# A change to a kernel

A Trainium2 kernel in Tile for eight cores. Each change is traced through the code before it is run; then its result is given, and at the end why.

## The inputs

From the reference program:

~~~python
kernel_name = 'mk_seq_preln_d2_jaxref_r4_528761'
~~~

The reference program's inputs, by name, type and shape, before any split over the cores:

~~~text
L0_attn_x: bfloat16 [4, 2048, 256]
L0_attn_qkv_w: bfloat16 [768, 256]
L0_attn_qkv_b: bfloat16 [768]
L0_attn_proj_w: bfloat16 [256, 256]
L0_attn_proj_b: bfloat16 [256]
L0_attn_projection_matrix: bfloat16 [64, 16]
L0_ffn_ln_gamma: bfloat16 [256]
L0_ffn_ln_beta: bfloat16 [256]
L0_ffn_mu: bfloat16 [256, 16, 16]
L0_ffn_scale: bfloat16 [1]
L0_ffn_w1: bfloat16 [16, 256, 64]
L0_ffn_b1: bfloat16 [16, 64]
L0_ffn_w2: bfloat16 [16, 64, 256]
L0_ffn_b2: bfloat16 [16, 256]
L1_attn_Wq: bfloat16 [256, 256]
L1_attn_Wk: bfloat16 [256, 256]
L1_attn_Wv: bfloat16 [256, 256]
L1_attn_Wo: bfloat16 [256, 256]
L1_ffn_router_w: bfloat16 [32, 256]
L1_ffn_expert_weights: bfloat16 [32, 256, 256]
~~~

## The kernel

This version passes the check below.

~~~python
import numpy as np
import concourse.bass as bass
from concourse import mybir
from concourse.libnrt import PhysicalAddress
from concourse.kernels.custom_comms.operand import DstId, remote_transfer
from concourse.kernels.custom_comms.subchip_allgather import plan
BF = mybir.dt.bfloat16
F32 = mybir.dt.float32
U32 = mybir.dt.uint32
AF = mybir.ActivationFunctionType
ALU = mybir.AluOpType
AX = mybir.AxisListType
PSUM = bass.MemoryType.PSUM
DRAM = bass.MemoryType.DRAM
GROUPS = [list(range(8))]
def input_shard_spec():
    return {
        "L0_attn_x": (("core_a", "core_b"), None, None),
        "L1_attn_Wq": ("hbm", None),
        "L1_attn_Wk": ("hbm", None),
        "L1_attn_Wv": ("hbm", None),
    }
def _tables():
    inv = 1.0 / (np.float32(10000.0) ** (np.arange(0, 16, 2, dtype=np.float32) / np.float32(16)))
    ang = np.arange(2048, dtype=np.float32)[None, :] * inv.astype(np.float32)[:, None]
    cos = np.repeat(np.cos(ang), 2, axis=0)
    sin = np.repeat(np.sin(ang), 2, axis=0)
    cs = np.concatenate([cos, sin], 0).astype(np.float32)
    p = np.arange(128)
    misc = np.zeros((128, 128 + 128 + 8 + 34 + 32), np.float32)
    misc[:, 0:128] = np.eye(128)
    misc[:, 128:256] = (p[:, None] // 32 == p[None, :] // 32) & (p[:, None] % 16 == p[None, :] % 16)
    misc[:, 256:264] = p[:, None] // 16 == np.arange(8)[None, :]
    misc[:, 264:298] = p[:, None] // 64 == np.arange(34)[None, :] // 17
    misc[:, 298:330] = np.arange(32)[None, :]
    return cs, misc
def kernel(tc, ins, outs):
    nc = tc.nc
    V, S, P, G = nc.vector, nc.scalar, nc.tensor, nc.gpsimd
    out = outs[0]
    cs_np, misc_np = _tables()
    cs_d = nc.inline_tensor(cs_np, name="cs_tab")
    misc_d = nc.inline_tensor(misc_np, name="misc_tab")
    rank_h = nc.sync.partition_id() % 2
    def pair_send(cc, sem, src, dst):
        for arm in tc.SwitchCoreId([mybir.EngineType.Pool], n=128):
            me = plan(2, arm.node_id_4 & 1)[arm.pa.phys]
            tr = []
            for dr, w in enumerate(me.writes):
                pa = PhysicalAddress.from_phys(w.dst)
                tr.append(remote_transfer(
                    dst_ids=[DstId(rid=pa.rid, pnc=pa.pnc)], dma_engine_mask=w.engines,
                    remote_sem=sem.sem, src=src(me.rank, dr), dst=dst(me.rank)))
            cc.remote_dma_fused(tr)
    from contextlib import ExitStack
    with ExitStack() as top:
        cst = top.enter_context(tc.tile_pool(name="cst", bufs=1))
        big = top.enter_context(tc.tile_pool(name="big", bufs=1))
        drm = top.enter_context(tc.tile_pool(name="drm", bufs=2, space=DRAM))
        st12 = ExitStack()
        b1 = st12.enter_context(tc.tile_pool(name="b1", bufs=1))
        wk = st12.enter_context(tc.tile_pool(name="wk", bufs=3))
        kvp_ = big.tile([128, 2, 272], F32, name="kvpeer")
        dsp = big.tile([128, 2, 2, 257], F32, name="dsp")
        yall = big.tile([128, 2, 4, 2, 256], BF, name="yall")
        x1 = big.tile([128, 8, 256], F32, name="x1")
        V1 = big.tile([128, 16, 8, 32], BF, name="V1")
        misc = cst.tile([128, 330], F32, name="misc")
        nc.scalar.dma_start(out=misc[:], in_=misc_d[:, :])
        wA = b1.tile([128, 6, 256], BF, name="wA")
        nc.scalar.dma_start(out=wA[:], in_=ins["L0_attn_qkv_w"][:, :].rearrange("(c p) d -> p c d", p=128))
        pm8 = b1.tile([64, 8, 16], BF, name="pm8")
        nc.scalar.dma_start(out=pm8[:], in_=ins["L0_attn_projection_matrix"][:, :].unsqueeze(1).to_broadcast([64, 8, 16]))
        bqc = b1.tile([128, 6], BF, name="bqc")
        nc.scalar.dma_start(out=bqc[:], in_=ins["L0_attn_qkv_b"][:].rearrange("(c p) -> p c", p=128))
        xb = b1.tile([128, 4, 2, 256], BF, name="xb")
        xs = ins["L0_attn_x"][0, :, :]
        xv = xs.rearrange("(i h s p) d -> h i p s d", i=4, h=2, s=2, p=128)
        xv2 = xs.rearrange("(i s h p) d -> h i p s d", i=4, h=2, s=2, p=128)
        for i in range(4):
            v_ = xv2 if i == 3 else xv
            nc.sync.dma_start(out=xb[:, i], in_=v_[bass.ds(rank_h, 1), i].rearrange("o p s d -> (o p) s d"))
        wP = b1.tile([128, 2, 256], BF, name="wP")
        nc.sync.dma_start(out=wP[:], in_=ins["L0_attn_proj_w"][:, :].rearrange("(c p) d -> p c d", p=128))
        muw = b1.tile([128, 2, 256], BF, name="muw")
        nc.sync.dma_start(out=muw[:], in_=ins["L0_ffn_mu"][:, :, :].rearrange("(c p) e s -> p c (e s)", p=128))
        bpr = b1.tile([128, 256], BF, name="bpr")
        V.memset(bpr[:], 0.0)
        nc.sync.dma_start(out=bpr[0:1, :], in_=ins["L0_attn_proj_b"][:].rearrange("(o d) -> o d", o=1))
        gam = b1.tile([128, 2, 256], BF, name="gam")
        bet = b1.tile([128, 2, 256], BF, name="bet")
        for nm, dst in (("gamma", gam), ("beta", bet)):
            for s_ in range(2):
                nc.sync.dma_start(out=dst[:, s_, :], in_=ins["L0_ffn_ln_" + nm][:].partition_broadcast(128))
        scl = b1.tile([128, 1], BF, name="scl")
        nc.sync.dma_start(out=scl[:], in_=ins["L0_ffn_scale"][:].partition_broadcast(128))
        wqkv1 = b1.tile([128, 3, 256], BF, name="wqkv1")
        for c, nm in enumerate(("Wq", "Wk", "Wv")):
            nc.sync.dma_start(out=wqkv1[:, c], in_=ins["L1_attn_" + nm][:, :])
        wO = b1.tile([128, 2, 256], BF, name="wO")
        nc.sync.dma_start(out=wO[:], in_=ins["L1_attn_Wo"][:, :].rearrange("(c p) d -> p c d", p=128))
        rwn = b1.tile([32, 256], BF, name="rwn")
        nc.sync.dma_start(out=rwn[:], in_=ins["L1_ffn_router_w"][:, :])
        b1n = b1.tile([16, 64], BF, name="b1n")
        nc.sync.dma_start(out=b1n[:], in_=ins["L0_ffn_b1"][:, :])
        b2n = b1.tile([16, 256], BF, name="b2n")
        nc.sync.dma_start(out=b2n[:], in_=ins["L0_ffn_b2"][:, :])
        w1 = b1.tile([128, 2, 16, 64], BF, name="w1")
        for c in range(2):
            nc.sync.dma_start(out=w1[:, c], in_=ins["L0_ffn_w1"][:, 128 * c : 128 * c + 128, :].rearrange("e p h -> p e h"))
        w2 = b1.tile([64, 16, 256], BF, name="w2")
        nc.sync.dma_start(out=w2[:], in_=ins["L0_ffn_w2"][:, :, :].rearrange("e p d -> p e d"))
        cs = cst.tile([128, 2048], F32, name="cs")
        for j in range(4):
            nc.sync.dma_start(out=cs[32 * j : 32 * j + 32, :], in_=cs_d[:, :])
        idb = cst.tile([128, 128], BF, name="idb")
        V.tensor_copy(idb[:], misc[:, 0:128])
        dup = cst.tile([128, 128], BF, name="dup")
        G.tensor_copy(dup[:], misc[:, 128:256])
        ones = cst.tile([128, 128], BF, name="ones")
        V.memset(ones[:], 1.0)
        hm = misc[:, 256:264]
        pmask = misc[:, 264:298]
        iota = misc[:, 298:330]
        mhalf = cst.tile([128, 8], F32, name="mhalf")
        V.memset(mhalf[:], -0.5)
        G.memset(V1[:], 1.0)
        BD = b1.tile([128, 8, 64], BF, name="BD")
        WT = b1.tile([128, 2, 6, 128], BF, name="WT")
        WpT = b1.tile([128, 2, 256], BF, name="WpT")
        mun = b1.tile([128, 2, 256], BF, name="mun")
        b1T = b1.tile([64, 16], F32, name="b1T")
        b2T = b1.tile([128, 2, 16], F32, name="b2T")
        WqT = cst.tile([128, 2, 2, 128], BF, name="WqT")
        WkT = cst.tile([128, 2, 2, 128], BF, name="WkT")
        Wv1T = cst.tile([128, 2, 128], BF, name="Wv1T")
        WoT = cst.tile([128, 2, 256], BF, name="WoT")
        rwT = cst.tile([128, 2, 32], BF, name="rwT")
        def rstd(o, v, eps, scale=None):
            n = v.shape[-1]
            t = wk.tile([128, 8], F32, tag="rst", name="rst")
            if scale is None:
                V.tensor_scalar(t[:, 0:n], v, eps, None, ALU.add)
            else:
                V.tensor_scalar(t[:, 0:n], v, scale, eps, ALU.mult, ALU.add)
            G.tensor_tensor(o, t[:, 0:n], mhalf[:, 0:n], ALU.pow)
        def stats(src, mv):
            st = wk.tile([128, 6], F32, tag="st", name="bnst")
            V.bn_stats(st[:], src)
            V.bn_aggr(mv, st[:])
        def ln1(i):
            mv = wk.tile([128, 2, 2], F32, tag="mv", name="mv1")
            for s in range(2):
                stats(xb[:, i, s], mv[:, s])
            rs = wk.tile([128, 2], F32, tag="rs", name="rs1")
            rstd(rs[:], mv[:, :, 1], 1e-5)
            y = wk.tile([128, 2, 256], BF, tag="y", name="y1")
            for s in range(2):
                V.tensor_scalar(y[:, s], xb[:, i, s], mv[:, s, 0:1], rs[:, s : s + 1], ALU.subtract, ALU.mult)
            V.memset(y[:, :, 0:1], 1.0)
            return y
        ys = {0: ln1(0)}
        wS = b1.tile([128, 6, 256], BF, name="wS")
        for c in range(6):
            w0 = wk.tile([128, 1], F32, tag="w0", name="w0")
            V.tensor_copy(w0[:], wA[:, c, 0:1])
            V.tensor_scalar(wS[:, c], wA[:, c], w0[:], None, ALU.subtract)
            V.tensor_copy(wS[:, c, 0:1], bqc[:, c : c + 1])
        with tc.tile_pool(name="ps0", bufs=2, space=PSUM) as ps0:
            pmT = ps0.tile([128, 64], BF, tag="t", name="pmT", bufs=4)
            P.transpose(pmT[:], pm8[:].rearrange("p h j -> p (h j)"), idb[0:64, 0:64])
            pmS = b1.tile([128, 64], F32, name="pmS")
            S.mul(pmS[:], pmT[:], 0.25)
            V.tensor_tensor(BD[:], pmS[:].unsqueeze(1).to_broadcast([128, 8, 64]), hm.unsqueeze(2).to_broadcast([128, 8, 64]), ALU.mult)
            bd = BD[:].rearrange("p h m -> p (h m)")
            for c3 in (1, 2, 0):
                for kc in range(2):
                    t = ps0.tile([128, 2, 128], BF, tag="t", name="trp", bufs=4)
                    for c in range(2):
                        P.transpose(t[:, c], wS[:, 2 * c3 + c, 128 * kc : 128 * kc + 128], idb[:])
                    (S.copy if kc else V.tensor_copy)(WT[:, kc, 2 * c3 : 2 * c3 + 2], t[:])
        xT = b1.tile([128, 2, 1024], BF, name="xT")
        eqT = b1.tile([128, 8, 1024], BF, name="eqT")
        mq = b1.tile([128, 8, 16], F32, name="mq")
        mke = b1.tile([128, 8, 16], F32, name="mke")
        gq = b1.tile([128, 8, 16], F32, name="gq")
        kT = b1.tile([128, 2, 1024], BF, name="kT")
        qT = b1.tile([128, 2, 1024], BF, name="qT")
        kvm = b1.tile([128, 272], F32, name="kvm")
        KV = b1.tile([128, 8, 34], BF, name="KV")
        S1 = b1.tile([128, 16, 17], F32, name="S1")
        yT = b1.tile([128, 4, 2, 256], BF, name="yT")
        dsm = b1.tile([128, 2, 257], F32, name="dsm")
        ccm = tc.collective(replica_groups=GROUPS, shared_outs=[kvp_[:], dsp[:], yall[:]], sems=6, alternate_barrier_sems=True)
        cc = st12.enter_context(ccm)
        with tc.tile_pool(name="ps1", bufs=1, space=PSUM) as ps1:
            def ct(shape, dt, name):
                return ps1.tile(shape, dt, tag="c", name=name, bufs=6)
            kv = ps1.tile([128, 272], F32, tag="kv", name="kv")
            sv = ps1.tile([128, 2], F32, tag="sv", name="sv")
            for i in range(4):
                if i < 3:
                    ys[i + 1] = ln1(i + 1)
                y = ys[i]
                tp = ct([128, 2, 2, 128], BF, "tp1")
                for s in range(2):
                    for kc in range(2):
                        P.transpose(tp[:, kc, s], y[:, s, 128 * kc : 128 * kc + 128], idb[:])
                        P.matmul(sv[:, kc : kc + 1], y[:, s, 128 * kc : 128 * kc + 128], ones[:, 0:1], start=(i == 0 and s == 0 and kc == 0), stop=(i == 3 and s == 1), skip_group_check=True)
                ch = slice(256 * i, 256 * i + 256)
                S.copy(xT[:, :, ch], tp[:].rearrange("p k s q -> p k (s q)"))
                for qk, dst in ((1, kT), (0, qT)):
                    pr = ct([128, 2, 256], F32, "pr")
                    for c in range(2):
                        for kc in range(2):
                            P.matmul(pr[:, c], WT[:, kc, 2 * qk + c], xT[:, kc, ch], start=kc == 0, stop=kc == 1)
                    S.copy(dst[:, :, ch], pr[:])
                for s in range(2):
                    t = 2 * i + s
                    tk = slice(128 * t, 128 * t + 128)
                    vps = ct([128, 256], F32, "vps")
                    for kc in range(2):
                        P.matmul(vps[:], xT[:, kc, tk], WT[:, kc, 4:6].rearrange("p c o -> p (c o)"), start=kc == 0, stop=kc == 1)
                    ek = wk.tile([128, 1024], BF, tag="ek", name="ek")
                    for c in range(2):
                        cp = ct([128, 512], F32, "cp")
                        P.matmul(cp[:], kT[:, c, tk], bd, start=True, stop=True)
                        S.activation(ek[:, 512 * c : 512 * c + 512], cp[:], AF.Exp)
                    e3 = ek[:].rearrange("p (h m) -> p h m", m=64)
                    mh = wk.tile([128, 16, 32], BF, tag="mh", name="mh")
                    V.tensor_tensor(mh[:], e3[:, :, 0:32], e3[:, :, 32:64], ALU.max)
                    V.tensor_tensor(mh[:, :, 0:16], mh[:, :, 0:16], mh[:, :, 16:32], ALU.max)
                    V.tensor_reduce(mke[:, t], mh[:, :, 0:16], AX.X, ALU.max)
                    rk = wk.tile([128, 16], F32, tag="rk", name="rk")
                    V.reciprocal(rk[:], mke[:, t])
                    vh = vps[:].rearrange("p (h v) -> p h v", v=16)
                    vp = wk.tile([128, 16, 17], BF, tag="vp", name="vp")
                    G.tensor_scalar(vp[:, :, 16], rk[:], 0.125, 0.0, ALU.mult, ALU.add)
                    V.scalar_tensor_tensor(vp[:, :, 0:16], vh, 0.125, rk[:].unsqueeze(2).to_broadcast([128, 16, 16]), ALU.mult, ALU.mult)
                    for p in range(8):
                        P.matmul(kv[:, 34 * p : 34 * p + 34], ek[:, 128 * p : 128 * p + 128], vp[:, 2 * p : 2 * p + 2].rearrange("p h v -> p (h v)"), start=(t == 0 and p == 0), stop=t == 7, skip_group_check=True)
            ysb = wk.tile([128, 2, 128], BF, name="ysb", bufs=1)
            V.tensor_copy(ysb[:], sv[:].unsqueeze(2).to_broadcast([128, 2, 128]))
            svp = ct([128, 256], F32, "svp")
            for kc in range(2):
                P.matmul(svp[:], ysb[:, kc], WT[:, kc, 4:6].rearrange("p c o -> p (c o)"), start=kc == 0, stop=kc == 1)
            svs = wk.tile([128, 16, 17], F32, name="svs", bufs=1)
            V.memset(svs[:, :, 16], 1024e-6)
            S.mul(svs[:, :, 0:16], svp[:].rearrange("p (h v) -> p h v", v=16), 1e-6)
            V.tensor_tensor(kvm[:], svs[:].rearrange("p h v -> p (h v)"), kv[:], ALU.add)
            pair_send(cc, cc.sems[0], lambda r, dr: kvm[:], lambda r: kvp_[:, r])
            cc.wait_inc(cc.sems[0], 16, acquire=[kvp_[:]])
            def transp(dst, src, n_in):
                n_out = dst.shape[0]
                t = ct([128, len(src), 128], BF, "trp")
                for c, s_ in enumerate(src):
                    P.transpose(t[0:n_out, c, 0:n_in], s_, idb[0:n_in, 0:n_in])
                S.copy(dst, t[0:n_out, :, 0:n_in])
            def weights():
                musq = b1.tile([128, 2, 256], BF, name="musq")
                G.tensor_tensor(musq[:], muw[:], muw[:], ALU.mult)
                for kc in range(2):
                    transp(WpT[:, kc].rearrange("p (c o) -> p c o", c=2), [wP[:, c, 128 * kc : 128 * kc + 128] for c in range(2)], 128)
                yield
                mn = ct([128, 2], F32, "mn")
                for hf in range(2):
                    for kc in range(2):
                        P.matmul(mn[:, hf : hf + 1], musq[:, kc, 128 * hf : 128 * hf + 128], ones[:, 0:1], start=kc == 0, stop=kc == 1)
                mr = b1.tile([128, 2], F32, name="mr")
                V.tensor_scalar(mr[:], mn[:], 1e-24, None, ALU.max)
                mrr = b1.tile([128, 2], F32, name="mrr")
                G.tensor_tensor(mrr[:], mr[:], mhalf[:, 0:2], ALU.pow)
                dgh = b1.tile([128, 2, 2, 128], BF, name="dgh")
                for hf in range(2):
                    G.tensor_tensor(dgh[:, hf, 0], idb[:], mrr[:, hf : hf + 1].to_broadcast([128, 128]), ALU.mult)
                yield
                for hf in range(2):
                    V.scalar_tensor_tensor(dgh[:, hf, 1], idb[:], mrr[:, hf : hf + 1], dgh[:, hf, 0], ALU.mult, ALU.subtract)
                yield
                rb = ct([128, 2, 128], F32, "rb")
                for hf in range(2):
                    for l in range(2):
                        P.matmul(rb[:, hf], ones[:], dgh[:, hf, l], start=l == 0, stop=l == 1)
                for kc in range(2):
                    V.tensor_tensor(mun[:, kc], muw[:, kc], rb[:].rearrange("p a b -> p (a b)"), ALU.mult)
                yield
                transp(Wv1T[:], [wqkv1[:, 2, 128 * kc : 128 * kc + 128] for kc in range(2)], 128)
                for kc in range(2):
                    transp(WoT[:, kc].rearrange("p (c o) -> p c o", c=2), [wO[:, c, 128 * kc : 128 * kc + 128] for c in range(2)], 128)
                yield
                transp(b1T[:].unsqueeze(1), [b1n[:]], 16)
                transp(b2T[:], [b2n[:, 128 * kc : 128 * kc + 128] for kc in range(2)], 16)
                transp(rwT[:], [rwn[:, 128 * kc : 128 * kc + 128] for kc in range(2)], 32)
                yield
                for wi, dst in ((0, WqT), (1, WkT)):
                    t = ct([128, 2, 128], BF, "trq")
                    for kc in range(2):
                        P.transpose(t[:, kc], wqkv1[:, wi, 128 * kc : 128 * kc + 128], idb[:])
                    s3 = t[:].rearrange("p k (h i two) -> p (k h) i two", h=8, two=2)
                    dv = dst[:].rearrange("p k g (j r) -> p (k g j) r", r=32)
                    S.copy(dv[:, :, 0:16], t[:].rearrange("p k (h r) -> p (k h) r", h=8))
                    dr = dv[:, :, 16:32].rearrange("p h (i two) -> p h i two", two=2)
                    S.mul(dr[:, :, :, 0], s3[:, :, :, 1], -1.0)
                    S.copy(dr[:, :, :, 1], s3[:, :, :, 0])
                    yield
            wgen = weights()
            def finish_kv():
                kvs = b1.tile([128, 272], F32, name="kvs")
                V.tensor_tensor(kvs[:], kvp_[:, 0], kvp_[:, 1], ALU.add)
                V.tensor_tensor(KV[:], kvs[:].rearrange("p (a b) -> p a b", b=34), pmask.unsqueeze(1).to_broadcast([128, 8, 34]), ALU.mult)
                sp = ct([128, 272], F32, "sps")
                P.matmul(sp[:], ones[:], KV[:].rearrange("p a b -> p (a b)"), start=True, stop=True)
                V.tensor_copy(S1[:].rearrange("p a b -> p (a b)"), sp[:])
                V.tensor_scalar(S1[:, :, 16:17], S1[:, :, 16:17], 1.0, None, ALU.add)
            for t in range(8):
                next(wgen, None)
                if t == 4:
                    finish_kv()
                tk = slice(128 * t, 128 * t + 128)
                for c in range(2):
                    cp = ct([128, 512], F32, "cp")
                    P.matmul(cp[:], qT[:, c, tk], bd, start=True, stop=True)
                    V.tensor_reduce(mq[:, t, 8 * c : 8 * c + 8], cp[:].rearrange("p (h m) -> p h m", m=64), AX.X, ALU.max)
                for p2 in range(2):
                    p, th = (t % 4) * 2 + p2, t // 4
                    cp = ct([128, 512], F32, "cpq")
                    P.matmul(cp[:], BD[:, 2 * (p % 4) : 2 * (p % 4) + 2].rearrange("p h m -> p (h m)"), qT[:, p // 4, 512 * th : 512 * th + 512], start=True, stop=True)
                    S.activation(eqT[:, p, 512 * th : 512 * th + 512], cp[:], AF.Exp)
                if t % 4 == 3:
                    S.activation(gq[:, t - 3 : t + 1], mq[:, t - 3 : t + 1], AF.Exp)
                    G.tensor_scalar(gq[:, t - 3 : t + 1], gq[:, t - 3 : t + 1], 8e-6, 0.0, ALU.mult, ALU.add)
            xn = b1.tile([128, 8, 257], BF, name="xn")
            G.memset(xn[:, :, 256:257], 1.0)
            ET = b1.tile([128, 2, 8, 128], BF, name="ET")
            rsum = cst.tile([128, 8], F32, name="rsum")
            sclf = cst.tile([128, 1], F32, name="sclf")
            V.tensor_copy(sclf[:], scl[:])
        with tc.tile_pool(name="ps2", bufs=1, space=PSUM) as ps2:
            dps = [ps2.tile([128, 257], F32, name=f"dps{hf}") for hf in range(2)]
            def tokens_a(i):
                tmp = wk.tile([128, 2, 16, 17], F32, tag="tmp", name="tmp", bufs=2)
                for s in range(2):
                    G.tensor_tensor(tmp[:, s], S1[:], gq[:, 2 * i + s].unsqueeze(2).to_broadcast([128, 16, 17]), ALU.mult)
                nm = wk.tile([128, 2, 16, 17], F32, tag="nm", name="nm", bufs=2)
                for s in range(2):
                    t = 2 * i + s
                    op = ps2.tile([128, 272], F32, tag="o", name="op", bufs=2)
                    for p in range(8):
                        P.matmul(op[:, 34 * p : 34 * p + 34], eqT[:, p, 128 * t : 128 * t + 128], KV[:, p], start=True, stop=True)
                    V.tensor_tensor(nm[:, s], op[:].rearrange("p (h v) -> p h v", v=17), tmp[:, s], ALU.add)
                rd = wk.tile([128, 2, 16], F32, tag="rd", name="rd")
                V.reciprocal(rd[:], nm[:, :, :, 16])
                at = wk.tile([128, 2, 16, 16], BF, tag="at", name="at")
                for s in range(2):
                    V.tensor_tensor(at[:, s], nm[:, s, :, 0:16], rd[:, s].unsqueeze(2).to_broadcast([128, 16, 16]), ALU.mult)
                tp = ps2.tile([128, 2, 2, 128], BF, tag="tp", name="tp2", bufs=2)
                for s in range(2):
                    for kc in range(2):
                        P.transpose(tp[:, s, kc], at[:, s].rearrange("p h v -> p (h v)")[:, 128 * kc : 128 * kc + 128], idb[:])
                aT = wk.tile([128, 2, 2, 128], BF, tag="aT", name="aT", bufs=2)
                S.copy(aT[:], tp[:])
                pp = ps2.tile([128, 2, 256], F32, tag="pp", name="pp", bufs=2)
                for s in range(2):
                    for kc in range(2):
                        P.matmul(pp[:, s], aT[:, s, kc], WpT[:, kc], start=kc == 0, stop=False)
                    P.matmul(pp[:, s], ones[:], bpr[:], start=False, stop=True)
                V.tensor_tensor(x1[:, 2 * i : 2 * i + 2], pp[:], xb[:, i], ALU.add)
                mv = wk.tile([128, 2, 2], F32, tag="mv", name="mv2")
                for s in range(2):
                    stats(x1[:, 2 * i + s], mv[:, s])
                rs = wk.tile([128, 2], F32, tag="rs", name="rs2")
                rstd(rs[:], mv[:, :, 1], 1e-10, 1.0 + 1e-5)
                xg = wk.tile([128, 2, 256], BF, tag="xg", name="xg", bufs=2)
                for s in range(2):
                    V.tensor_scalar(xg[:, s], x1[:, 2 * i + s], mv[:, s, 0:1], rs[:, s : s + 1], ALU.subtract, ALU.mult)
                V.tensor_tensor(xg[:], xg[:], gam[:], ALU.mult)
                V.tensor_tensor(xn[:, 2 * i : 2 * i + 2, 0:256], xg[:], bet[:], ALU.add)
            def tokens_b(i):
                n2 = wk.tile([128, 2], F32, tag="n2", name="n2")
                for s in range(2):
                    sq = wk.tile([128, 256], BF, tag="sq", name="sq", bufs=2)
                    S.activation(sq[:], xn[:, 2 * i + s, 0:256], AF.Square, accum_out=n2[:, s : s + 1])
                V.tensor_scalar(n2[:], n2[:], 1e-24, None, ALU.max)
                rn = wk.tile([128, 2], F32, tag="rn", name="rn")
                G.tensor_tensor(rn[:], n2[:], mhalf[:, 0:2], ALU.pow)
                G.tensor_tensor(rn[:], rn[:], sclf[:].to_broadcast([128, 2]), ALU.mult)
                tp = ps2.tile([128, 2, 2, 128], BF, tag="tp", name="tp3", bufs=2)
                for s in range(2):
                    for kc in range(2):
                        P.transpose(tp[:, s, kc], xn[:, 2 * i + s, 128 * kc : 128 * kc + 128], idb[:])
                xnT = wk.tile([128, 2, 2, 128], BF, tag="xnT", name="xnT", bufs=2)
                S.copy(xnT[:], tp[:])
                lp = ps2.tile([128, 2, 256], F32, tag="pp", name="lp", bufs=2)
                for s in range(2):
                    for kc in range(2):
                        P.matmul(lp[:, s], xnT[:, s, kc], mun[:, kc], start=kc == 0, stop=kc == 1)
                E_ = wk.tile([128, 2, 256], BF, tag="E", name="E_", bufs=2)
                for s in range(2):
                    S.activation(E_[:, s], lp[:, s], AF.Exp, scale=rn[:, s : s + 1], accum_out=rsum[:, 2 * i + s : 2 * i + s + 1])
                return E_
            def tokens_c(i, E_):
                for s in range(2):
                    t = 2 * i + s
                    for hf in range(2):
                        P.matmul(dps[hf][:], E_[:, s, 128 * hf : 128 * hf + 128], xn[:, t], start=t == 0, stop=t == 7)
            def tokens_d(i, E_):
                tp = ps2.tile([128, 2, 2, 128], BF, tag="tp", name="tp4", bufs=2)
                for hf in range(2):
                    for s in range(2):
                        P.transpose(tp[:, hf, s], E_[:, s, 128 * hf : 128 * hf + 128], idb[:])
                S.copy(ET[:, :, 2 * i : 2 * i + 2], tp[:])
            Es = {}
            for op_ in "a0 a1 b0 a2 c0 d0 b1 a3 c1 d1 b2 c2 d2 b3 c3".split():
                i = int(op_[1])
                if op_[0] == "a":
                    tokens_a(i)
                elif op_[0] == "b":
                    Es[i] = tokens_b(i)
                elif op_[0] == "c":
                    tokens_c(i, Es[i])
                else:
                    tokens_d(i, Es[i])
            for hf in range(2):
                (S.copy if hf else V.tensor_copy)(dsm[:, hf], dps[hf][:])
            pair_send(cc, cc.sems[1], lambda r, dr: dsm[:], lambda r: dsp[:, r])
            cc.wait_inc(cc.sems[1], 16, acquire=[dsp[:]])
            tokens_d(3, Es[3])
            V.reciprocal(rsum[:], rsum[:])
            gd = wk.tile([128, 1], F32, name="gd", bufs=1)
            S.activation(gd[:], rsum[:, 7:8], AF.Gelu)
            dsum = wk.tile([128, 2, 257], F32, name="dsum", bufs=1)
            V.tensor_tensor(dsum[:], dsp[:, 0], dsp[:, 1], ALU.add)
            dr_ = wk.tile([128, 2], F32, name="dr_", bufs=1)
            V.reciprocal(dr_[:], dsum[:, :, 256])
            si = wk.tile([128, 2, 256], BF, name="si", bufs=1)
            for hf in range(2):
                V.tensor_scalar(si[:, hf], dsum[:, hf, 0:256], dr_[:, hf : hf + 1], None, ALU.mult)
            siT = wk.tile([128, 2, 256], BF, name="siT", bufs=1)
            for kc in range(2):
                tp = ps2.tile([128, 2, 128], BF, tag="tp", name="tp5", bufs=2)
                for hf in range(2):
                    P.transpose(tp[:, hf], si[:, hf, 128 * kc : 128 * kc + 128], idb[:])
                (S.copy if kc else V.tensor_copy)(siT[:, kc], tp[:].rearrange("p a b -> p (a b)"))
            hp = ps2.tile([64, 256], F32, tag="pp", name="hp", bufs=2)
            for e in range(16):
                for kc in range(2):
                    P.matmul(hp[:, 16 * e : 16 * e + 16], w1[:, kc, e], siT[:, kc, 16 * e : 16 * e + 16], start=kc == 0, stop=kc == 1)
            h1 = wk.tile([64, 16, 16], F32, name="h1", bufs=1)
            V.tensor_tensor(h1[:], hp[:].rearrange("p (e s) -> p e s", s=16), b1T[:].unsqueeze(2).to_broadcast([64, 16, 16]), ALU.add)
            hg = wk.tile([64, 256], BF, name="hg", bufs=1)
            S.activation(hg[:], h1[:].rearrange("p e s -> p (e s)"), AF.Gelu)
            so_p = ps2.tile([128, 2, 256], F32, tag="o", name="so_p", bufs=2)
            for e in range(16):
                for kc in range(2):
                    P.matmul(so_p[:, kc, 16 * e : 16 * e + 16], w2[:, e, 128 * kc : 128 * kc + 128], hg[:, 16 * e : 16 * e + 16], start=True, stop=True)
            soT = wk.tile([128, 2, 256], BF, name="soT", bufs=1)
            for kc in range(2):
                V.tensor_tensor(soT[:, kc].rearrange("p (e s) -> p e s", s=16), so_p[:, kc].rearrange("p (e s) -> p e s", s=16), b2T[:, kc].unsqueeze(2).to_broadcast([128, 16, 16]), ALU.add)
            so = wk.tile([128, 2, 256], BF, name="so", bufs=1)
            for hf in range(2):
                tp = ps2.tile([128, 2, 128], BF, tag="tp", name="tp6", bufs=2)
                for kc in range(2):
                    P.transpose(tp[:, kc], soT[:, kc, 128 * hf : 128 * hf + 128], idb[:])
                S.copy(so[:, hf], tp[:].rearrange("p a b -> p (a b)"))
            gd2 = wk.tile([128, 1], F32, name="gd2", bufs=1)
            S.activation(gd2[:], so[:, 0, 0:1], AF.Exp)
            mv = wk.tile([128, 8, 2], F32, name="mv3", bufs=1)
            rs = wk.tile([128, 8], F32, name="rs3", bufs=1)
            for i in range(4):
                for t in (2 * i, 2 * i + 1):
                    cb_ = ps2.tile([128, 256], F32, tag=("pp", "o")[t % 2], name="cmb", bufs=2)
                    for hf in range(2):
                        P.matmul(cb_[:], ET[:, hf, t], so[:, hf], start=hf == 0, stop=hf == 1)
                    V.scalar_tensor_tensor(x1[:, t], cb_[:], rsum[:, t : t + 1], x1[:, t], ALU.mult, ALU.add)
                    stats(x1[:, t], mv[:, t])
                t2 = slice(2 * i, 2 * i + 2)
                rstd(rs[:, t2], mv[:, t2, 1], 1e-5)
            for i in range(4):
                t2 = slice(2 * i, 2 * i + 2)
                tp = ps2.tile([128, 2, 2, 128], BF, tag="tp", name="tp7", bufs=2)
                y = wk.tile([128, 2, 256], BF, tag="y3", name="y3", bufs=2)
                for s in range(2):
                    t = 2 * i + s
                    V.tensor_scalar(y[:, s], x1[:, t], mv[:, t, 0:1], rs[:, t : t + 1], ALU.subtract, ALU.mult)
                    for kc in range(2):
                        P.transpose(tp[:, kc, s], y[:, s, 128 * kc : 128 * kc + 128], idb[:])
                S.copy(yT[:, i], tp[:].rearrange("p k s q -> p k (s q)"))
                pair_send(cc, cc.sems[2 + i], lambda r, dr, i=i: yT[:, i], lambda r, i=i: yall[:, r, i])
                cc.wait_inc(cc.sems[2 + i], 16, acquire=[yall[:, :, i]])
        st12.close()
        st3 = top
        wk = st3.enter_context(tc.tile_pool(name="wk3", bufs=2))
        b3 = st3.enter_context(tc.tile_pool(name="b3", bufs=1))
        psS = st3.enter_context(tc.tile_pool(name="psS", bufs=2, space=PSUM))
        psO = st3.enter_context(tc.tile_pool(name="psO", bufs=1, space=PSUM))
        psA = st3.enter_context(tc.tile_pool(name="psA", bufs=1, space=PSUM))
        psM = st3.enter_context(tc.tile_pool(name="psM", bufs=2, space=PSUM))
        pP = st3.enter_context(tc.tile_pool(name="pP", bufs=6))
        UN = [(0, 0, 512), (1, 0, 512), (2, 0, 512), (3, 0, 256), (3, 256, 256)]
        Q2 = b3.tile([128, 2, 2048], BF, name="Q2")
        K2 = b3.tile([128, 2, 2048], BF, name="K2")
        ew = b3.tile([128, 2, 32, 256], BF, name="ew")
        for c in range(2):
            for q in range(2):
                nc.sync.dma_start(out=ew[:, c, 16 * q : 16 * q + 16], in_=ins["L1_ffn_expert_weights"][16 * q : 16 * q + 16, 128 * c : 128 * c + 128, :].rearrange("e p d -> p e d"))
        oall = [b3.tile([128, 2, u[2] // 256, 128], BF, name=f"oall{k}") for k, u in enumerate(UN)]
        land = [b3.tile([128, 8, u[2] // 256, 256], BF, name=f"land{k}") for k, u in enumerate(UN)]
        cc = st3.enter_context(tc.collective(replica_groups=GROUPS, shared_outs=[o[:] for o in oall] + [l[:] for l in land], sems=10, alternate_barrier_sems=True))
        def yrhs(qi, kc):
            if qi == 3:
                return yall[:, :, qi, kc, :].rearrange("p h (s q) -> p s h q", s=2)
            return yall[:, :, qi, kc, :]
        def proj_items(qi):
            sl = slice(512 * qi, 512 * qi + 512)
            for g in range(2):
                kp = psM.tile([128, 512], F32, tag="m", name="kp")
                for kc in range(2):
                    P.matmul(kp[:], WkT[:, kc, g], yrhs(qi, kc), start=kc == 0, stop=kc == 1)
                km = wk.tile([128, 512], BF, tag="km", name="km")
                V.tensor_tensor(km[:], kp[:], cs[:, sl], ALU.mult)
                yield 500
                qp = psM.tile([128, 512], F32, tag="m", name="qp")
                for kc in range(2):
                    P.matmul(qp[:], WqT[:, kc, g], yrhs(qi, kc), start=kc == 0, stop=kc == 1)
                V.tensor_tensor(Q2[:, g, sl], qp[:], cs[:, sl], ALU.mult)
                k2 = psM.tile([128, 512], F32, tag="m", name="k2")
                P.matmul(k2[:], dup[:], km[:], start=True, stop=True)
                V.tensor_copy(K2[:, g, sl], k2[:])
                yield 750
            vp4 = psM.tile([128, 4, 128], F32, tag="m", name="vp4")
            for kb in range(4):
                h_, s_ = (kb % 2, kb // 2) if qi == 3 else (kb // 2, kb % 2)
                for kc in range(2):
                    P.matmul(vp4[:, kb], yall[:, h_, qi, kc, 128 * s_ : 128 * s_ + 128], Wv1T[:, kc], start=kc == 0, stop=kc == 1)
            V.tensor_copy(V1[:, 4 * qi : 4 * qi + 4, :, 0:16], vp4[:].rearrange("p k (h v) -> p k h v", v=16))
            yield 550
        st = {}
        def moe_prep(k):
            ci, q0, nq = UN[k]
            ns = nq // 256
            s0 = q0 // 256
            ts = [2 * ci + s0 + s for s in range(ns)]
            y4T = wk.tile([128, 2, 128 * ns], BF, tag=f"y4T{ns}", name="y4T")
            wT = wk.tile([32, 128 * ns], BF, tag=f"wT{ns}", name="wT")
            tp = psM.tile([128, ns, 2, 128], BF, tag="m", name="tp8")
            for s in range(ns):
                for kc in range(2):
                    P.transpose(tp[:, s, kc], oall[k][:, kc, s, :], idb[:])
            oT = wk.tile([128, ns, 2, 128], BF, tag="oT", name="oT")
            V.tensor_copy(oT[:], tp[:])
            yield -900
            ap_ = psM.tile([128, ns, 256], F32, tag="m", name="ap_")
            for s in range(ns):
                for kc in range(2):
                    P.matmul(ap_[:, s], oT[:, s, kc], WoT[:, kc], start=kc == 0, stop=kc == 1)
            mv = wk.tile([128, ns, 2], F32, tag="mv", name="mv4")
            V.tensor_tensor(x1[:, ts[0] : ts[0] + ns], ap_[:], x1[:, ts[0] : ts[0] + ns], ALU.add)
            for s in range(ns):
                stats(x1[:, ts[s]], mv[:, s])
            rs = wk.tile([128, ns], F32, tag="rs", name="rs4")
            rstd(rs[:], mv[:, :, 1], 1e-5)
            y = wk.tile([128, ns, 256], BF, tag="y", name="y4")
            for s in range(ns):
                V.tensor_scalar(y[:, s], x1[:, ts[s]], mv[:, s, 0:1], rs[:, s : s + 1], ALU.subtract, ALU.mult)
            yield -3600
            tp = psM.tile([128, ns, 2, 128], BF, tag="m", name="tp9")
            for s in range(ns):
                for kc in range(2):
                    P.transpose(tp[:, s, kc], y[:, s, 128 * kc : 128 * kc + 128], idb[:])
            V.tensor_copy(y4T[:].rearrange("p k (s q) -> p s k q", s=ns), tp[:])
            yield -900
            lg = psM.tile([128, ns, 32], F32, tag="m", name="lg")
            for s in range(ns):
                for kc in range(2):
                    P.matmul(lg[:, s], y4T[:, kc, 128 * s : 128 * s + 128], rwT[:, kc], start=kc == 0, stop=kc == 1)
            ls = wk.tile([128, ns, 32], F32, tag="ls", name="ls")
            V.tensor_copy(ls[:], lg[:])
            wt = wk.tile([128, ns, 32], BF, tag="wt", name="wt")
            for s in range(ns):
                m8 = wk.tile([128, 8], F32, tag="m8", name="m8")
                i8 = wk.tile([128, 8], U32, tag="i8", name="i8")
                V.max_with_indices(m8[:], i8[:], ls[:, s])
                i8f = wk.tile([128, 2], F32, tag="i8f", name="i8f")
                V.tensor_copy(i8f[:], i8[:, 0:2])
                nm1 = wk.tile([128, 1], F32, tag="nm1", name="nm1")
                V.tensor_scalar(nm1[:], m8[:, 0:1], -1.0, None, ALU.mult)
                ex = wk.tile([128, 32], F32, tag="ex", name="ex")
                sm = wk.tile([128, 1], F32, tag="sm", name="sm")
                S.activation(ex[:], ls[:, s], AF.Exp, bias=nm1[:], accum_out=sm[:])
                rsm = wk.tile([128, 1], F32, tag="rsm", name="rsm")
                V.reciprocal(rsm[:], sm[:])
                mk = wk.tile([128, 32], F32, tag="mkk", name="mkk")
                V.tensor_scalar(mk[:], iota, i8f[:, 0:1], None, ALU.is_equal)
                V.scalar_tensor_tensor(mk[:], iota, i8f[:, 1:2], mk[:], ALU.is_equal, ALU.add)
                V.scalar_tensor_tensor(wt[:, s], ex[:], rsm[:], mk[:], ALU.mult, ALU.mult)
            yield -4800
            tw = psM.tile([32, ns, 128], BF, tag="m", name="tw")
            for s in range(ns):
                P.transpose(tw[:, s], wt[:, s], idb[:])
            V.tensor_copy(wT[:], tw[:].rearrange("p s q -> p (s q)"))
            wd = drm.tile([32, 128 * ns], BF, tag=f"wd{ns}", name="wd")
            nc.sync.dma_start(out=wd[:], in_=wT[:])
            wB = pP.tile([128, 32, 128 * ns], BF, tag="wB", name="wB", bufs=2)
            for q0_, q1_ in ((0, 4), (4, 10), (10, 16), (16, 24), (24, 32)):
                nc.sync.dma_start(out=wB[:, q0_:q1_], in_=wd[q0_:q1_, :].rearrange("e t -> (e t)").partition_broadcast(128).rearrange("p (e t) -> p e t", e=q1_ - q0_))
            st[k] = (y4T, wB, ts)
            yield -6500
        def moe_main(k):
            ci, q0, nq = UN[k]
            ns = nq // 256
            y4T, wB, ts = st[k]
            ac = psA.tile([128, ns, 256], F32, tag="ac", name="ac")
            for e in range(32):
                z = pP.tile([128, 2, 128 * ns], BF, tag="z", name="z", bufs=6)
                V.tensor_tensor(z[:], y4T[:], wB[:, e].unsqueeze(1).to_broadcast([128, 2, 128 * ns]), ALU.mult)
                for s in range(ns):
                    for kc in range(2):
                        P.matmul(ac[:, s], z[:, kc, 128 * s : 128 * s + 128], ew[:, kc, e], start=(e == 0 and kc == 0 and s == 0), stop=(e == 31 and kc == 1), skip_group_check=True)
                    yield 265
            ob = wk.tile([128, ns, 256], BF, tag="obf", name="obf")
            V.tensor_tensor(ob[:], ac[:], x1[:, ts[0] : ts[0] + ns], ALU.add)
            inc = cc.remote_dma_broadcast_einops(land[k][:].rearrange("p r s d -> p r (s d)"), ob[:].rearrange("p s d -> p (s d)"), remote_sem=cc.sems[5 + k], repeat="R p f -> S p R f")
            cc.wait_inc(cc.sems[5 + k], inc, acquire=[land[k][:]])
            for b in range(4):
                base = 512 * ci + q0
                if ns == 2:
                    ov = out[b, base : base + 512, :].rearrange("(c p) d -> p c d", p=128)
                else:
                    ov = out[b, base : base + 256, :].rearrange("(c p) d -> p c d", p=128)
                (nc.sync if b % 2 else nc.scalar).dma_start(out=ov, in_=land[k][:, 2 * b : 2 * b + 2].rearrange("p h s d -> p (h s) d"))
            yield 0
        class Filler:
            def __init__(self):
                self.now = 0
                self.credit = 0
                self.pcred = 0
                self.ptot = 3 * 3050
                self.proj = []
                self.prep = []
                self.main = []
                self.done = -1
            def need(self, chunk):
                while self.proj and self.proj[0][0] <= chunk:
                    for _ in self.proj.pop(0)[1]:
                        pass
            def step_prep(self, force=False):
                if not self.prep:
                    return 0
                e = self.prep[0]
                if (UN[e[0]][2] == 512 and e[0] > self.done + 2) or (self.now < e[2] and not force):
                    return 0
                c = next(e[1], None)
                if c is None:
                    self.prep.pop(0)
                    self.main.append([e[0], moe_main(e[0]), e[2]])
                    return 1
                e[2] = max(self.now, e[2]) - c
                return 250
            def step_main(self, force=False):
                if not self.main:
                    return 0
                e = self.main[0]
                if self.now < e[2] and not force:
                    return 0
                c = next(e[1], None)
                if c is None:
                    self.done = e[0]
                    self.main.pop(0)
                    if self.main:
                        self.main[0][2] = max(self.main[0][2], self.now + 1500)
                    return 1
                return c
            def step_proj(self):
                if not self.proj:
                    return 0
                c = next(self.proj[0][1], None)
                if c is None:
                    self.proj.pop(0)
                    return 1
                return c
            def one(self):
                return self.step_prep() or self.step_main()
            def step(self, n, left):
                if self.proj:
                    self.pcred += self.ptot / 17
                    while self.proj and self.pcred > 0:
                        self.pcred -= self.step_proj()
                self.credit = min(self.credit + left, 1500)
                while self.credit > 0:
                    c = self.one()
                    if not c:
                        break
                    self.credit -= c
            def drain(self):
                while self.prep or self.main:
                    c = self.step_prep() or self.step_main()
                    if not c:
                        c = self.step_prep(True) or self.step_main(True)
                        self.now = max(self.now, self.main[0][2] if self.main else 0)
                    self.now += c
        fil = Filler()
        steps = []
        for k, (ci, q0, nq) in enumerate(UN):
            nkb = (512 * ci + q0 + nq) // 128
            npk = 512 // nq
            for g in range(2):
                for kb0 in range(0, nkb, npk):
                    steps.append((k, g, kb0, npk, nkb))
        Pt = {}
        Oc = {}
        ons = {}
        def qk(n, hp_):
            k, g, kb0, npk, nkb = steps[n]
            ci, q0, nq = UN[k]
            Q0 = 512 * ci + q0
            sp = psS.tile([128, 2, npk, nq], F32, tag="S", name="sp")
            pt = pP.tile([128, 2, npk, nq], BF, tag="P", name="pt")
            for b in range(npk):
                kb = kb0 + b
                c0 = max(0, 128 * kb - Q0)
                for jj in range(2):
                    j = 2 * hp_ + jj
                    P.matmul(sp[:, jj, b, c0:nq], K2[32 * j : 32 * j + 32, g, 128 * kb : 128 * kb + 128], Q2[32 * j : 32 * j + 32, g, Q0 + c0 : Q0 + nq], start=True, stop=True, tile_position=(32 * j, 0))
            c00 = max(0, 128 * kb0 - Q0)
            c01 = max(0, 128 * (kb0 + npk - 1) - Q0)
            if npk == 1 or c01 == c00:
                S.activation(pt[:, :, :, c00:nq], sp[:, :, :, c00:nq], AF.Exp, scale=0.25)
            else:
                for b in range(npk):
                    c0 = max(0, 128 * (kb0 + b) - Q0)
                    S.activation(pt[:, :, b, c0:nq], sp[:, :, b, c0:nq], AF.Exp, scale=0.25)
            for b in range(npk):
                c0 = 128 * (kb0 + b) - Q0
                if c0 >= 0:
                    G.affine_select(pt[:, :, b, c0 : c0 + 128], pt[:, :, b, c0 : c0 + 128], pattern=[[0, 2], [1, 128]], compare_op=ALU.is_ge, fill=0.0, base=0, channel_multiplier=-1)
            Pt[n, hp_] = pt
        def av(n):
            k, g, kb0, npk, nkb = steps[n]
            ci, q0, nq = UN[k]
            Q0 = 512 * ci + q0
            if kb0 == 0:
                Oc[k, g] = psO.tile([128, nq], F32, tag="O", name="O")
            O = Oc[k, g]
            for b in range(npk):
                kb = kb0 + b
                c0 = max(0, 128 * kb - Q0)
                for j in range(4):
                    P.matmul(O[32 * j : 32 * j + 32, c0:nq], V1[:, kb, 4 * g + j, :], Pt[n, j // 2][:, j % 2, b, c0:nq], start=kb == 0, stop=kb == nkb - 1, tile_position=(0, 32 * j))
            if kb0 + npk == nkb:
                ob = wk.tile([128, nq], BF, tag="ob", name="ob")
                V.tensor_copy(ob[:], O[:])
                return (k, g, ob)
        def fin(k, g, ob):
            nq = UN[k][2]
            nt = nq // 128
            if g == 0:
                ons[k] = wk.tile([128, nt, 2, 64], BF, tag="on", name="on")
            on = ons[k]
            tp = psM.tile([128, nt, 4, 32], BF, tag="m", name="tpo")
            for c in range(nt):
                P.transpose(tp[:, c].rearrange("p a b -> p (a b)"), ob[:, 128 * c : 128 * c + 128], idb[:])
            rc = wk.tile([128, nt, 4], F32, tag="rc", name="rc")
            V.reciprocal(rc[:], tp[:, :, :, 16])
            V.tensor_tensor(on[:, :, g].rearrange("p c (j v) -> p c j v", v=16), tp[:, :, :, 0:16], rc[:].unsqueeze(3).to_broadcast([128, nt, 4, 16]), ALU.mult)
            if g == 1:
                hn = nt // 2
                pair_send(cc, cc.sems[k], lambda r, dr: on[:, hn * dr : hn * dr + hn], lambda r: oall[k][:, r])
                cc.wait_inc(cc.sems[k], 16, acquire=[oall[k][:]])
                fil.prep.append([k, moe_prep(k), fil.now + 5500])
        need = {0: 0, 1: 1, 2: 2, 3: 3}
        with tc.manual_schedule(engines={mybir.EngineType.PE}):
            for _ in proj_items(0):
                pass
            fil.proj = [(qi, proj_items(qi)) for qi in range(1, 4)]
            qk(0, 0)
            late = None
            for n in range(len(steps) + 2):
                if n < len(steps):
                    qk(n, 1)
                if n + 1 < len(steps):
                    fil.need(need[UN[steps[n + 1][0]][0]])
                    qk(n + 1, 0)
                if late:
                    fin(*late)
                    late = None
                if 1 <= n <= len(steps):
                    late = av(n - 1)
                if n < len(steps):
                    k, g, kb0, npk, nkb = steps[n]
                    ci, q0, nq = UN[k]
                    cols = sum(nq - max(0, 128 * (kb0 + b) - 512 * ci - q0) for b in range(npk))
                    t = 120 + 4 * cols / 1.2
                    fil.now += t
                    fil.step(n, t - 3 * cols / 1.95 - 200)
            fil.drain()
~~~

## The check

Each version is built for the chip and then run in the instruction-level simulator with its race detector on. The run must end, and the outputs must be finite and agree with the reference within bounds. A version can fail by a data race, a semaphore race, a deadlock, NaN or inf, wrong values, a read of memory that it has not written, or a refusal by the build. The simulator fills memory that was never written with NaN and refuses most reads of bytes that still belong to an earlier tile. Tile gives a tile its slot at its first write; tiles of one tag take their slots in the order in which the code first writes them, while other ready work may be reordered; a deadlock over slots is found when the kernel is built. The race detector takes semaphore waits and drains, with what follows from them, as order. Queue order serves between TensorE's matmuls and transposes, except in the row-tile case below; on another engine it does not order a compute instruction's write after an earlier compute instruction's read, whatever the distance. It also counts as data races, when nothing orders them, two engines on one PSUM bank and 32-partition quadrant, reads included; two matmuls from different row tiles of one tiling mode into one bank and quadrant; and two Pool instructions in which different Q7 cores both read or both write the same 16 partitions, the cores being counted from each operand's start partition. A wait on an engine's compute instruction covers its earlier compute instructions. Most reads of SBUF or PSUM bytes last written under another tensor's name are refused, padding included.

## Change 1, to the kernel above

~~~diff
--- before.py
+++ after.py
@@ -548,7 +548,7 @@
                     P.transpose(tp[:, s, kc], oall[k][:, kc, s, :], idb[:])
             oT = wk.tile([128, ns, 2, 128], BF, tag="oT", name="oT")
             V.tensor_copy(oT[:], tp[:])
-            yield -900
+            yield -700
             ap_ = psM.tile([128, ns, 256], F32, tag="m", name="ap_")
             for s in range(ns):
                 for kc in range(2):
@@ -568,7 +568,7 @@
                 for kc in range(2):
                     P.transpose(tp[:, s, kc], y[:, s, 128 * kc : 128 * kc + 128], idb[:])
             V.tensor_copy(y4T[:].rearrange("p k (s q) -> p s k q", s=ns), tp[:])
-            yield -900
+            yield -700
             lg = psM.tile([128, ns, 32], F32, tag="m", name="lg")
             for s in range(ns):
                 for kc in range(2):
@@ -593,7 +593,7 @@
                 V.tensor_scalar(mk[:], iota, i8f[:, 0:1], None, ALU.is_equal)
                 V.scalar_tensor_tensor(mk[:], iota, i8f[:, 1:2], mk[:], ALU.is_equal, ALU.add)
                 V.scalar_tensor_tensor(wt[:, s], ex[:], rsm[:], mk[:], ALU.mult, ALU.mult)
-            yield -4800
+            yield -4300
             tw = psM.tile([32, ns, 128], BF, tag="m", name="tw")
             for s in range(ns):
                 P.transpose(tw[:, s], wt[:, s], idb[:])
@@ -604,7 +604,7 @@
             for q0_, q1_ in ((0, 4), (4, 10), (10, 16), (16, 24), (24, 32)):
                 nc.sync.dma_start(out=wB[:, q0_:q1_], in_=wd[q0_:q1_, :].rearrange("e t -> (e t)").partition_broadcast(128).rearrange("p (e t) -> p e t", e=q1_ - q0_))
             st[k] = (y4T, wB, ts)
-            yield -6500
+            yield -6000
         def moe_main(k):
             ci, q0, nq = UN[k]
             ns = nq // 256
@@ -634,6 +634,7 @@
                 self.now = 0
                 self.credit = 0
                 self.pcred = 0
+                self.live = False
                 self.ptot = 3 * 3050
                 self.proj = []
                 self.prep = []
@@ -664,11 +665,13 @@
                     return 0
                 c = next(e[1], None)
                 if c is None:
+                    self.live = False
                     self.done = e[0]
                     self.main.pop(0)
                     if self.main:
                         self.main[0][2] = max(self.main[0][2], self.now + 1500)
                     return 1
+                self.live = True
                 return c
             def step_proj(self):
                 if not self.proj:
@@ -680,17 +683,25 @@
                 return c
             def one(self):
                 return self.step_prep() or self.step_main()
-            def step(self, n, left):
+            def step(self, left):
+                used = 0
                 if self.proj:
                     self.pcred += self.ptot / 17
                     while self.proj and self.pcred > 0:
-                        self.pcred -= self.step_proj()
+                        c = self.step_proj()
+                        self.pcred -= c
+                        used += c
                 self.credit = min(self.credit + left, 1500)
                 while self.credit > 0:
                     c = self.one()
                     if not c:
                         break
                     self.credit -= c
+                    used += c
+                if used < 500 and not self.live:
+                    w = psA.tile([128, 2, 256], F32, tag="ac", name="warm")
+                    for _ in range(int((630 - used) / 130)):
+                        P.matmul(w[:, 0], WoT[:, 0, 0:128], WoT[:, 1], start=True, stop=True)
             def drain(self):
                 while self.prep or self.main:
                     c = self.step_prep() or self.step_main()
@@ -766,7 +777,7 @@
                 hn = nt // 2
                 pair_send(cc, cc.sems[k], lambda r, dr: on[:, hn * dr : hn * dr + hn], lambda r: oall[k][:, r])
                 cc.wait_inc(cc.sems[k], 16, acquire=[oall[k][:]])
-                fil.prep.append([k, moe_prep(k), fil.now + 5500])
+                fil.prep.append([k, moe_prep(k), fil.now + 4000])
         need = {0: 0, 1: 1, 2: 2, 3: 3}
         with tc.manual_schedule(engines={mybir.EngineType.PE}):
             for _ in proj_items(0):
@@ -791,5 +802,5 @@
                     cols = sum(nq - max(0, 128 * (kb0 + b) - 512 * ci - q0) for b in range(npk))
                     t = 120 + 4 * cols / 1.2
                     fil.now += t
-                    fil.step(n, t - 3 * cols / 1.95 - 200)
+                    fil.step(t - 3 * cols / 1.95 - 200)
             fil.drain()
~~~

### Trace

1. The hunks in diff order.
 - `moe_prep`: yields -900/-900/-4800/-6500 become -700/-700/-4300/-6000. Only the numbers the Filler reads change, hence the place of later segments in PE order.
 - `Filler.__init__`: new `self.live = False`.
 - `step_main`: `live` goes False on exhaustion and True after a successful `next`.
 - `step`: signature `step(self, left)`, new count `used`, and a warm-up block: `psA` tile `[128, 2, 256]` F32, tag "ac", matmuls from `WoT` into `w[:, 0]`.
 - `fin`: start offset 5500 becomes 4000.
 - Main loop: call becomes `fil.step(t - 3 * cols / 1.95 - 200)`.

2. Python names. Does every use match the new signature? The only call of `step` is in the main loop and now passes one argument; `n` was not used in the old body. `psA`, `WoT`, `P` and `F32` are locals of `kernel` or module globals, so the method reaches them. `c` is assigned before use in both loops. Closed.

3. Operand legality. `P.matmul(w[:, 0], WoT[:, 0, 0:128], WoT[:, 1], start=True, stop=True)`: stationary is 128 partitions by 128 columns bf16, moving is 128 by 256 bf16, output is 128 by 256 F32, 1024 B inside one bank. The Trainium skill's PSUM page wants at most 512 fp32 columns in one bank and fp32 output for matmuls; both hold. The repeat count is `int((630 - used) / 130)` with `used < 500`: `used = 0` gives 4, `used = 265` gives 2, and just below 500 gives 1. The tile is therefore always written when it is made.

4. PSUM space. `sp` is 2 x 512 x 4 = 4096 B, 2 banks, bufs 2: 4 banks. psO 1, psA 1, psM 2: 8 in all. The new tile is 2 x 256 x 4 = 2048 B under tag "ac" with bufs 1, the size that `ac` with ns=2 already had. The total stays 8.

5. Who writes `WoT` before the first warm matmul? `weights()` has eight yields: after WpT, dgh row 0, dgh row 1, mun, WoT, rwT, WqT and WkT. The loop `for t in range(8): next(wgen, None)` reaches all eight, and the fifth segment runs `transp(WoT[:, kc]..., ...)` for both kc, filling all 256 columns. `WoT` is in `cst`, alive to the end, and Tile orders the PE read after the S copy. Written and finite.

6. Filler by hand. `ptot / 17` = 9150 / 17 = 538. At n=0 `pcred` = 538; the first segment returns 500, leaving 38; the second returns 750, leaving -712. `used` = 1250, so no warm tile. At n=1 `pcred` = -174, so no projection step; `prep` and `main` are empty; `used` = 0 and `live` is False, so 4 warm matmuls go into a free psA slot. At n=2 `pcred` = 364, one segment of 500 runs, and the test `500 < 500` is false. The first warm thus precedes every `ac`.

7. Question: can a warm tile be requested while an `ac` accumulation is open, with one slot? That would block PE for ever, since the remaining accumulation matmuls would sit behind the warm matmul in PE's manual order. The first `next` of `moe_main` makes `ac`, issues the matmuls of e=0, s=0 and yields 265; `step_main` then sets `self.live = True` before returning. The warm test is at the end of `step`, after the loop, so it sees True. `live` stays True in all middle trips, including steps where no credit is left and no main segment is taken.

8. The end of a main. The trip after e=31 emits the add `ob = ac + x1`, the send, the wait and the output DMAs, and yields 0. `live` is set True again and `one()` returns 0, ending the loop. In a later step `next` gives None, and `live` becomes False. By then the last matmul and the only read of `ac` have been traced. If the same loop starts the next main, `live` is True again at the test. `main` runs strictly from `self.main[0]`, so two mains are never open. The slot cycle asked about in step 7 does not arise.

9. Does the wait of a warm tile on the old `ac` close a longer cycle? PE waits for the V add; the add needs the earlier ac matmuls, `x1` and an "obf" slot (bufs 2), whose older tile is released by an earlier send. That send depends on earlier adds and collective operations, whose PE work was traced before. Nothing in the chain needs PE instructions after the warm matmul. All eight cores run the same traced PE order, so peer waits depend on the corresponding earlier work. Closed.

10. Accumulation bits. A warm matmul sets `has_written` on columns 0-255 of the psA bank. Does that spoil `ac`? The first ac matmul has `start=(e == 0 and kc == 0 and s == 0)`. The skill's PSUM page states that such a matmul clears the whole 2 KiB bank on the quadrants written, here all four. With ns=2, the s=1, kc=0 matmul then meets clear bits and overwrites columns 256-511; with ns=1 only 0-255 are used. No warm value or stale byte is added. The add reads only columns that `ac` itself wrote, and `w[:, 1]`, never written, is never read.

11. Races on the bank. Warm after `ac`: PE write after V read, ordered by Tile's slot release. Warm after warm and `ac` after warm are both PE, full 128-row matmuls, and queue order serves. The row-tiled `qk` matmuls write psS banks, the column-tiled `av` ones psO, so no row-tile conflict reaches psA.

12. Is an unread tile a problem? The release of `w` depends on its accessors, which are the matmuls. `gd` and `gd2` are likewise written and never read in a version that builds, so an unread result is not refused as such; they are SBUF tiles, which leaves a small doubt for PSUM.

13. Retimed yields. Could prep start before `oall[k]` arrives? The transposes read `oall[k]` under `acquire=[oall[k][:]]`, so an earlier place in PE order only makes PE wait. The needed send precedes it: `fin` traces `pair_send` and `wait_inc` before appending to `prep`.

14. Slot lifetimes under the new order. For k=2, `e[0] > self.done + 2` demands main 0 finished, which protects the two `y4T2` and `wB` slots. k=3 is not gated, so `wB(3)` may be traced before main 1 ends; its DMA waits on `wB(1)`, whose readers are V multiplies that need neither `wB(3)` nor PE work of main 3. That main comes after mains 1 and 2 in PE order. `wB(4)` waits on main 2 in the same manner. No cycle.

15. `drain` has no warm block. A yield of 0 falls to the forced call, which continues to the next segment or returns 1. Each gated prep has its predecessors in `main`, so the loop ends. Semaphore use is unchanged: `sems[k]` and `sems[5 + k]` once each.

16. Weighing. No fault found. The riskiest access is the warm write into the single "ac" slot; `if used < 500 and not self.live`, with `self.live = True` after the first trip, keeps it outside open accumulations, and the whole-bank clear of `ac`'s first matmul guards the values. The forecast is a pass, with slight doubt over the builder's treatment of the unread PSUM tile.

Verdict before the run: it passes the check (chance of passing: 90 in 100).

### Result

The version passed the check.

## Why change 1 passed

A near version deadlocked:

~~~text
concourse.bass_interp.DeadlockException: Deadlock detected!
Tile warm_3507 (needed by I-3508, InstMatmult from kernel.py::701) is waiting for a slot of tag 'ac' of pool 'psA' (bufs=1); all of that tag's slots are held by ac_3212.
Tile z_3644 (needed by I-3645, InstTensorTensor from kernel.py::615) is waiting for a slot of tag 'z' (without tag= or offset=, a tile's tag is its name) of pool 'pP' (bufs=6); all of that tag's slots are held by z_3556, z_3562, z_3592, z_3612, z_3618, z_3638.
If the tiles on a line above must be live at the same time, raise bufs= for their tag or give some of them another tag.
[cut]
~~~

From that version to this one:

~~~diff
--- before.py
+++ after.py
@@ -635,4 +635,5 @@
                 self.credit = 0
                 self.pcred = 0
+                self.live = False
                 self.ptot = 3 * 3050
                 self.proj = []
@@ -665,4 +666,5 @@
                 c = next(e[1], None)
                 if c is None:
+                    self.live = False
                     self.done = e[0]
                     self.main.pop(0)
@@ -670,4 +672,5 @@
                         self.main[0][2] = max(self.main[0][2], self.now + 1500)
                     return 1
+                self.live = True
                 return c
             def step_proj(self):
@@ -696,5 +699,5 @@
                     self.credit -= c
                     used += c
-                if used < 500:
+                if used < 500 and not self.live:
                     w = psA.tile([128, 2, 256], F32, tag="ac", name="warm")
                     for _ in range(int((630 - used) / 130)):
~~~

PE runs under `tc.manual_schedule`, and tag "ac" of `psA` has one slot, which `moe_main` keeps from its first matmul until `ob` has been read out of it. The change adds a second user of that slot, the warm tile, on the same PE queue. It could most easily have broken if a warm matmul were placed between two matmuls of an open `ac`: PE would wait for the slot, and the matmuls that let the slot go would stand behind it.

The line that prevents this is `if used < 500 and not self.live`. `step_main` sets `self.live = True` after each trip that yields and clears it only on exhaustion, when the add that reads `ac` has already been traced.

The near version tests only `used < 500`. Its message says warm_3507 waits for the "ac" slot held by ac_3212. The z line fits: all six z slots are held, likely because the matmuls that read them come after I-3508 in PE order; the message is cut there. The rule about one slot and PE order comes from the code and the message.

The values hold as well: the first `ac` matmul has `start` true, and the PSUM page says that this clears the whole bank's bits on the quadrants written, so nothing left by a warm matmul is added.

On a chip. No chip run of this version is shown, and a pass in the simulator leaves that open.

The trace in hindsight. The forecast was right. Step 7 decided it: it asks about a warm tile inside an open accumulation, names the block on PE, and closes it with the place of `self.live = True`; step 8 closes the far end. The near version's message confirms that hazard. Recounted: 9150 / 17 = 538, then 38, -712, -174 and 364; warm counts 4, 2 and 1; eight yields in `weights()`; eight PSUM banks. The pass settles step 12's open doubt: a PSUM tile written and never read is not refused here. It also agrees with steps 9 and 14, which found no longer cycle over slots.

To carry over. When filler work on a manually ordered engine takes a tile from a one-slot tag that another generator keeps open across yields, check that a flag set at every yield and cleared only after the last read keeps the filler out of that interval.
